# A change to a kernel

A Trainium2 kernel in raw Bass. Each change is traced through the code before it is run; then its result is given, and at the end why.

## The inputs

The reference program's inputs, by name, type and shape:

~~~text
x: float32 [32, 64, 512]
ctx_4096: float32 [32, 64, 512]
fside_Bx32xSxS2_0: float32 [32, 32, 64, 64]
mask_BxSxS2_bk0: bool [32, 64, 64]
g_xattn: float32 [1]
g_ffn: float32 [1]
L0_xattn_Wq: float32 [512, 4096]
L0_xattn_Wk: float32 [512, 4096]
L0_xattn_Wv: float32 [512, 4096]
L0_xattn_Wo: float32 [4096, 512]
L0_ffn_c1_w: float32 [16, 512]
L0_ffn_c2_w: float32 [1792, 16]
L0_ffn_w1: float32 [1792, 512]
L0_ffn_w2t: float32 [1792, 512]
~~~

## The kernel

This version passes the check below. Parts that the changes do not touch are left out, as marked.

~~~python
from contextlib import ExitStack
import numpy as np
import concourse.bass as bass
from concourse import mybir
F32 = mybir.dt.float32
F32R = mybir.dt.float32r
BF16 = mybir.dt.bfloat16
U8 = mybir.dt.uint8
ALU = mybir.AluOpType
ACT = mybir.ActivationFunctionType
AX = mybir.AxisListType
B, S, D, H, DH = 32, 64, 512, 32, 128
INTER, SPARSITY, RANK = 1792, 32, 16
P = 128
PAIRS = B * S // P
HALVES = 2
PPH = PAIRS // HALVES
TB = 512
CH = D // P
SCALE = float(np.float32(1.0) / np.sqrt(np.float32(DH)))
# ... lines 21 to 23 left out
UNITS = ([("k", 0, u) for u in range(4)] + [("v", 0, u) for u in range(16)] +
# ... lines 25 to 27 left out
NU = len(UNITS)
KQ_UNITS = [n for n, u in enumerate(UNITS) if u[0] != "v"]
V_UNITS = [n for n, u in enumerate(UNITS) if u[0] == "v" and u[2] % 2 == 0]
JOBS = sorted([(n, False, i) for i, n in enumerate(KQ_UNITS)] + [(n, True, i) for i, n in enumerate(V_UNITS)])
JOB_OF = {f: r for r, (f, _, _) in enumerate(JOBS)}
XI = {1: 0, 2: 1, 3: 2, 4: 6, 5: 3, 6: 4, 7: 5}
WI = {1: 0, 2: 1, 3: 3, 4: 2, 5: 4, 6: 5, 7: 6}
# ... lines 35 to 37 left out
CHUNK = [(0, 2, 0), (3, 6, 2), (6, 8, 5)]
LN_AT = 4
G = 8
HG = 4
# ... lines 42 to 47 stand in the diff
IB = [(0, 512), (512, 512), (1024, 512), (1536, 256)]
TGRP = [(0, 4), (4, 4), (8, 4), (12, 2)]
X2R = 5
FU = 256
def pieces():
    out = []
    for it in range(1, ITERS):
        for i in range(2):
            out.append(("wo", 2 * it + i, PIECE, PPH * (it - 1) + 3 + 2 * i, "dve", "pool"))
# ... lines 57 to 61 left out
    out += [("w2", n, PIECE, SLOTS + 9, "act", "pool" if n % 2 else "dve") for n in range(7)]
# ... lines 63 to 90 left out
def build(nc, x, ctx_t, bias, mask, gates, wq, wk, wv, wo, c1, c2, w1, w2, out):
    PIECES = pieces()
# ... lines 93 to 98 left out
    for use, b in F_USES:
# ... lines 100 to 106 left out
    with ExitStack() as whole:
        arena_kb = 207
        base = (nc.sbuf_base + 31) // 32 * 32
        whole.enter_context(nc.sbuf_tensor("arena", [P, arena_kb * 256], F32))
        def at(name, shape, dt, kb):
            return nc.alloc_sbuf_tensor_at(name, shape, dt, offset=base + int(kb * 1024))
        def sem(name):
            return whole.enter_context(nc.semaphore(name))
        banks = whole.enter_context(nc.psum_tensor("bank", [P, 8, 512], F32))
        bank = [banks[:, i, :] for i in range(8)]
        ident = at("ident", [P, P], F32, 0)
        mask_add = at("mask_add", [P, PAIRS, S], BF16, 0.5)
# ... lines 119 to 135 left out
        valid = tiny("row_has_key", [P, PAIRS], F32, 64)
# ... lines 137 to 148 left out
        o_c = {c: [at(f"{c}_{i}", [P, TB], F32, 176 + 4 * k + 2 * i) for i in range(2)]
               for k, c in enumerate(("c11", "c22", "c21", "c12"))}
# ... lines 151 to 156 left out
        mask_in = at("mask_in", [P, PAIRS, S], U8, 206)
        kt = [at(f"kt{i}", [P, HG, 2 * TB], F32, (4, 60)[i]) for i in range(2)]
        qt = [at(f"qt{i}", [P, HG, 2 * TB], F32, (20, 76)[i]) for i in range(2)]
        v = [at(f"v{i}", [P, PPH, 2, 2, DH], F32, (36, 92)[i]) for i in range(2)]
        bias_in = [at(f"bias_in{i}", [P, PPH, HG * S], F32, (52, 108)[i]) for i in range(2)]
# ... lines 162 to 176 stand in the diff
        pick = at("selector", [P, INTER], F32, 68)
        first = [at(f"first_max{i}", [P, NBLK, SPARSITY], BF16, 75 + 3.5 * i) for i in range(2)]
        hm = at("h_picked", [P, INTER], F32, 82)
        is_max = at("is_max", [P, NBLK, SPARSITY], BF16, 109)
        w2s = [[at(f"w2_{n}_{i}", [P, PIECE], F32R, kb) for n, kb in zip(("hi", "lo"), q)]
               for i, q in enumerate(((97, 101), (116, 120), (124, 128), (176, 180), (184, 188), (192, 196),
                                      (132, 105)))]
        x2 = [at(f"x1_tile{i}", [P, D], F32, kb) for i, kb in enumerate((136, 138, 140, 112.5, 157))]
        fxn = [at(f"xn{i}", [P, D], F32, kb) for i, kb in enumerate((204, 142))]
        c1s = [at(f"c1_{n}", [P, CH, P], F32R, 144 + 2 * k) for k, n in enumerate(("hi", "lo"))]
# ... lines 187 to 193 stand in the diff
        xfirst_in = [[sem(f"dma_first_tokens{k}_{j}") for j in range(2)] for k in range(2)]
        lnx_in = sem("dma_ln_x")
        xn_out = sem("dma_xn_t")
        o_out = {c: [sem(f"dma_store_{c}_{i}") for i in range(2)] for c in o_c}
# ... lines 198 to 230 left out
        x1_out = [sem(f"dma_x1_store{i}") for i in range(PPH)]
        pe_score = sem("pe_score")
        pe_pt = sem("pe_pt")
        pe_pv = sem("pe_pv")
        pe_wo = sem("pe_wo")
        act_gate = sem("act_gate")
        act_exp = sem("act_exp")
        act_pt = sem("act_pt")
        act_chi = sem("act_chi")
        act_hi = sem("act_hi")
        dve_mask = sem("dve_mask")
        dve_s = sem("dve_s")
        dve_max = sem("dve_max")
        dve_p = sem("dve_p")
        dve_clo = sem("dve_clo")
        dve_wo = sem("dve_wo")
        dve_acc = sem("dve_acc")
        dve_hi = sem("dve_hi")
        dve_lo = sem("dve_lo")
        pool_bm = sem("pool_bm")
# ... lines 251 to 271 left out
        full = slice(None)
# ... lines 273 to 283 left out
        def job_at(r):
            f, is_v, _ = JOBS[r]
            return (f - 2, f - 2, f - 1) if is_v else (f - 2, f - 1, f - 1)
        def job_raw(r):
            _, is_v, i = JOBS[r]
            return vraw[i % 2] if is_v else kraw[i % 2]
        def job_dest(r):
            _, is_v, i = JOBS[r]
            return vw[i // 8][i % 2] if is_v else kw[i % 2]
        def job_raw_in(r):
            _, is_v, i = JOBS[r]
# ... lines 295 to 304 left out
        def dest(kind, i):
# ... lines 306 to 310 left out
            if kind == "w2":
# ... lines 312 to 317 left out
        def source(kind, i):
# ... lines 319 to 322 left out
            t = {"w1": w1, "w2": w2, "c2": c2}[kind]
            return t[:, i * PIECE:min((i + 1) * PIECE, t.shape[1])]
        def dest_free(kind, i):
            if kind == "wo":
# ... lines 327 to 337 stand in the diff
                return [split_done(piece_no[("w2", 5)])]
            return []
        hi_sem = {"dve": dve_hi, "act": act_hi}
        lo_sem = {"dve": dve_lo, "pool": pool_lo}
        def pieces_to(n, column):
            return sum(q[column] == PIECES[n][column] for q in PIECES[:n + 1])
        def hi_done(n):
            return hi_sem[PIECES[n][4]], pieces_to(n, 4)
        def split_done(n):
            return lo_sem[PIECES[n][5]], pieces_to(n, 5)
        def bank_free(use):
# ... lines 349 to 355 stand in the diff
        @block.sync
        def _(sp):
            def load_weights(r):
                f, is_v, i = JOBS[r]
# ... lines 360 to 372 left out
            def load_tokens(i, sub):
                if i < 2:
                    src = ctx_t[i, sub]
                else:
                    sp.wait_ge(xn_out, 16 * PPH * (i - 1))
# ... lines 378 to 402 left out
            def load_kt(it):
# ... lines 404 to 408 left out
                elif it == 1:
                    sp.wait_ge(pe_p[3], NU)
                else:
                    sp.wait_ge(pe_score, PPH // 2 * (it - 1))
                if it == G:
                    for c in o_out:
                        for i in range(2):
                            sp.wait_ge(o_out[c][i], stored(NU - 2 + i))
                sp.dma_start(kt[it % 2][:, :, :], k_d[it].rearrange("p h a t -> p h (a t)"))\
                    .then_inc(kt_in[it % 2], 16)
            def load_qt(it):
                sp.dma_start(qt[it % 2][:, :, :], q_d[it].rearrange("p h a t -> p h (a t)"))\
# ... lines 421 to 427 stand in the diff
                    sp.wait_ge(pe_pv, PPH * (it - 1))
                for h in range(2):
                    for i in range(2):
                        sp.dma_start(v[it % 2][h * S:(h + 1) * S, :, :, i, :].rearrange("k p b d -> k (p b) d"),
                                     v_d[it][:, :, i, h, :].rearrange("p (b k) d -> k (p b) d", b=2))\
                            .then_inc(v_in[it % 2], 16)
            def load_piece(n):
                kind, i, cols = PIECES[n][:3]
                if n >= 2:
                    sp.wait_ge(*split_done(n - 2))
                elif n == 0:
                    sp.wait_ge(pool_wo0, 2)
                else:
                    sp.wait_ge(pe_p[3], NU)
                sp.dma_start(raw[n % 2][:, 0:cols], source(kind, i)).then_inc(raw_in[n % 2], 16)
            def load_x(t):
                if t >= 2:
                    sp.wait_ge(dve_acc, t - 1)
                sp.dma_start(xres[t % 2][:, :], x[t]).then_inc(xres_in[t % 2], 16)
            def store_x1(t):
                sp.wait_ge(dve_acc, t + 1)
                sp.dma_start(x1_d[t], acc[:, t % PPH, :]).then_inc(x1_out[t % PPH], 16)
            def load_x2(t):
# ... lines 451 to 457 stand in the diff
                sp.dma_start(x2[t % X2R][:, :], x1_d[t]).then_inc(x2_in[t % X2R], 16)
            load_weights(0)
            first_tokens(0, 0)
# ... lines 461 to 464 left out
            for n in range(NU):
# ... lines 466 to 553 left out
            for c in o_out:
                for i in range(2):
                    sp.wait_ge(o_out[c][i], stored(NU - 2 + i))
            sp.wait_ge(xn_out, 16 * PAIRS)
        @block.gpsimd
        def _(pool):
            pool.memset(ident[:, :], 0.0).then_inc(pool_own, 1)
# ... lines 561 to 567 left out
            def sums(r):
                w = job_raw(r)
                pool.wait_ge(*job_raw_in(r))
                pool.tensor_tensor(w[:, 5, :], w[:, 0, :], w[:, 3, :], ALU.add).then_inc(pool_own, 1)
                pool.tensor_tensor(w[:, 7, :], w[:, 1, :], w[:, 0, :], ALU.subtract).then_inc(pool_own, 1)
                own[0] += 2
                pool.wait_ge(pool_own, own[0])
                pool.tensor_tensor(w[:, 6, :], w[:, 5, :], w[:, 1, :], ALU.subtract).then_inc(pool_own, 1)
                own[0] += 1
                pool.wait_ge(pool_own, own[0])
                pool.tensor_tensor(w[:, 4, :], w[:, 2, :], w[:, 6, :], ALU.subtract).then_inc(pool_wadd, 1)
            def lo_part(r, part):
                a, b = ((1, 4), (4, 8))[part]
                hi, lo = (t[:, a - 1:b - 1, :, :].rearrange("p a b c -> p a (b c)") for t in job_dest(r))
                pool.wait_ge(act_whi, weight_part(r, part))
                pool.tensor_tensor(lo, job_raw(r)[:, a:b, :], hi.bitcast(F32), ALU.subtract)\
                    .then_inc(pool_wlo, 1)
            def do_rstd(n):
# ... lines 586 to 588 left out
                pool.tensor_scalar(veps[n % 2][:, :], mv[n % 2][:, 1:2], EPS, None, ALU.add)\
# ... lines 590 to 594 left out
            def do_bm(s):
                it, p = divmod(s, PPH)
                if s == 0:
# ... lines 598 to 609 stand in the diff
                hi, lo = dest(kind, i)
                pool.wait_ge(*hi_done(n))
                pool.tensor_tensor(lo, raw[n % 2][:, 0:cols], hi.bitcast(F32), ALU.subtract)\
                    .then_inc(pool_lo, 1)
            def rank(t):
                pool.wait_ge(dve_e, t + 1)
                pool.tensor_tensor(is_max[:, :, :], is_max[:, :, :],
                                   rank_w[:, :].unsqueeze(1).broadcast_to([P, NBLK, SPARSITY]), ALU.mult)\
# ... lines 618 to 624 left out
            for n in range(NU):
                for r in range(2, len(JOBS)):
                    _, a, b = job_at(r)
# ... lines 628 to 634 left out
                t, late = divmod(n - LN_AT, 2)
                if 0 <= t < PAIRS and not late:
                    do_rstd(t)
                for i in range(2):
                    if n == 84 + 3 * i:
                        hi, lo = dest("wo", i)
                        pool.wait_ge(dve_wo0, i + 1)
# ... lines 642 to 652 stand in the diff
                if s == SLOTS - 1:
                    do_rstd(LN + 2)
                if s == SLOTS:
# ... lines 656 to 659 left out
                for n in range(NP):
                    if PIECES[n][3] == s and PIECES[n][5] == "pool":
                        do_lo(n)
            for n in range(NP):
                if PIECES[n][0] == "w2" and PIECES[n][5] == "pool":
# ... lines 665 to 672 left out
        def _(act):
            def hi_part(r, part):
                a, b = ((1, 4), (4, 8))[part]
                hi = job_dest(r)[0][:, a - 1:b - 1, :, :].rearrange("p a b c -> p a (b c)")
# ... lines 677 to 682 left out
                act.activation(hi, job_raw(r)[:, a:b, :], ACT.Copy).then_inc(act_whi, 1)
            def token_hi(i, sub, chunk):
# ... lines 685 to 691 left out
                act.activation(xs[i % 2][0][:, m:m + b - a, :, sub * 256:(sub + 1) * 256],
                               token_raw(i, sub)[:, a:b, :].rearrange("p m (c t) -> p m c t", c=2),
                               ACT.Copy).then_inc(act_xhi, 1)
            def copy_p1(n):
# ... lines 696 to 698 left out
                act.activation(e1[n % 2][:, :], bank[n % 2][:, :], ACT.Copy).then_inc(act_e1, 1)
            def copy_c11(n):
                act.wait_ge(pe_p[2], n + 1)
                if n >= 2:
                    act.wait_ge(o_out["c11"][n % 2], stored(n - 2))
# ... lines 704 to 731 stand in the diff
            token_hi(0, 1, 0)
            hi_part(1, 0)
            copy_p1(0)
# ... lines 735 to 743 left out
            for n in range(NU):
# ... lines 745 to 750 left out
                for r in range(2, len(JOBS)):
                    _, a, b = job_at(r)
# ... lines 753 to 770 left out
            def hi_piece(n):
# ... lines 772 to 775 left out
                act.activation(dest(kind, i)[0], raw[n % 2][:, 0:cols], ACT.Copy).then_inc(act_hi, 1)
            def fx_hi(t):
# ... lines 778 to 781 left out
                act.activation(xft[u % 2][0][:, :, a * P:(a + 1) * P],
                               bank[f_bank[("x", t)]][:, :].rearrange("p (c t) -> p c t", c=CH),
                               ACT.Copy).then_inc(act_fx, 1)
            def sel(t, k):
# ... lines 786 to 789 left out
                act.activation(pick[:, a:a + w], bank[f_bank[("sel", t, k)]][:, 0:w], ACT.Copy)\
                    .then_inc(act_i, 1)
            def ht_hi(t, k):
                a, w = TGRP[k]
                act.wait_ge(pe_ht, 4 * t + k + 1)
                if t:
                    act.wait_ge(pe_ou, 4 * (t - 1) + k + 1)
                act.activation(hmt[0][:, a:a + w, :].rearrange("p a b -> p (a b)"),
# ... lines 798 to 820 stand in the diff
            fx_hi(3)
            act.wait_ge(pe_wo, SLOTS)
            act.wait_ge(dve_acc, PAIRS)
            w2_at = piece_no[("w2", 0)]
# ... lines 825 to 839 left out
        def _(dve):
# ... lines 841 to 849 left out
            def token_sum(i, sub, k):
# ... lines 851 to 860 left out
                dve.tensor_tensor(w[:, o, :], w[:, a, :], w[:, b, :], ALU.subtract).then_inc(dve_t, 1)
                sums_done[0] += 1
            def token_lo(i, sub, chunk):
                a, b, m = CHUNK[chunk]
                dve.wait_ge(act_xhi, token_part(i, sub, chunk))
                hi, lo = (t[:, m:m + b - a, :, sub * 256:(sub + 1) * 256] for t in xs[i % 2])
                dve.tensor_tensor(lo, token_raw(i, sub)[:, a:b, :].rearrange("p m (c t) -> p m c t", c=2),
                                  hi.bitcast(F32), ALU.subtract).then_inc(dve_xlo, 1)
# ... lines 869 to 875 left out
            def ln_norm(n, o, src):
                dve.wait_ge(pool_rstd, n + 1)
                dve.tensor_scalar(o, src, mv[n % 2][:, 0:1], rstd[n % 2][:, :],
                                  ALU.subtract, ALU.mult).then_inc(dve_xn, 1)
# ... lines 880 to 885 left out
            def sum_u2(n):
# ... lines 887 to 890 left out
                dve.tensor_tensor(u2[:, :], bank[2][:, :], e1[n % 2][:, :], ALU.add).then_inc(dve_u2, 1)
            def sum_u3(n):
# ... lines 893 to 896 left out
                dve.tensor_tensor(u3[:, :], bank[3 + n % 2][:, :], u2[:, :], ALU.add).then_inc(dve_u3, 1)
# ... lines 898 to 910 left out
            def token_step(n, k):
                for i, n0 in SET_FROM.items():
                    sub, m = divmod(n - n0, 5)
                    if 0 <= sub < 2:
                        if m < 2:
                            token_sum(i, sub, 2 * m + k)
                        elif m == 2:
                            token_lo(i, sub, k)
                        elif m == 3 and k == 0:
                            token_lo(i, sub, 2)
            def masks():
# ... lines 922 to 924 left out
                dve.tensor_scalar(mask_add[:, :, :], mask_in[:, :, :], -MASKED, MASKED, ALU.mult, ALU.add)\
                    .then_inc(dve_mask, 1)
                dve.tensor_reduce(valid[:, :], mask_in[:, :, :], AX.X, ALU.max).then_inc(dve_mask, 1)
            def scores(s):
                dve.wait_ge(pe_score, s // 2 + 1)
                dve.wait_ge(pool_bm, s + 1)
# ... lines 931 to 940 stand in the diff
                    .then_inc(dve_max, 1)
            def probs(s):
                it, p = divmod(s, PPH)
                tile = PPH * (it // G) + p
# ... lines 945 to 954 stand in the diff
            token_lo(0, 1, 0)
            for sub in range(2):
                token_sum(0, sub, 0)
# ... lines 958 to 966 left out
            for n in range(NU):
# ... lines 968 to 998 left out
            sum_c12(NU - 1)
            def split(n):
                kind, i, cols, _, by_hi, by_lo = PIECES[n]
                hi, lo = dest(kind, i)
                r = raw[n % 2][:, 0:cols]
                if by_hi == "dve":
# ... lines 1005 to 1007 left out
                    dve.tensor_copy(hi, r).then_inc(dve_hi, 1)
                if by_lo == "dve":
                    dve.wait_ge(*hi_done(n))
                    if kind != "c2":
                        dve.tensor_tensor(lo, r, hi.bitcast(F32), ALU.subtract).then_inc(dve_lo, 1)
                        return
                    after(sign_done[0])
                    dve.scalar_tensor_tensor(out=lo, in0=hi.bitcast(F32), scalar=less_hi[:, :],
# ... lines 1016 to 1023 stand in the diff
                dve.wait_ge(pe_wo, s + 1)
                b = bank[WO_BANK[s % 2]][:, :]
                if it % G == 0:
                    if it:
                        dve.wait_ge(x1_out[p], 16)
                    elif s == 0:
                        for c in o_out:
                            for i in range(2):
                                dve.wait_ge(o_out[c][i], stored(NU - 2 + i))
                    dve.tensor_copy(acc[:, p, :], b).then_inc(dve_wo, 1)
                    return
                dve.tensor_tensor(acc[:, p, :], acc[:, p, :], b, ALU.add).then_inc(dve_wo, 1)
                if it % G == G - 1:
                    dve.wait_ge(*loaded(xres_in, tile))
                    dve.wait_ge(dve_wo, s + 1)
                    dve.scalar_tensor_tensor(out=acc[:, p, :], in0=acc[:, p, :], scalar=gate[:, 0:1],
                                             in1=xres[tile % 2][:, :], op0=ALU.mult, op1=ALU.add)\
                        .then_inc(dve_acc, 1)
            def f_stats(ts_):
                for t in ts_:
                    dve.wait_ge(*loaded(x2_in, t))
                    ln_stats(LN + t, x2[t % X2R][:, :])
            def f_norm(ts_):
                for t in ts_:
                    if t >= 2:
                        dve.wait_ge(pe_x, t - 1)
                    elif t == 0:
                        dve.wait_ge(xn_out, 16 * PAIRS)
                    ln_norm(LN + t, fxn[t % 2][:, :], x2[t % X2R][:, :])
# ... lines 1053 to 1059 left out
            def low_rank(u):
                dve.wait_ge(pe_t, u + 1)
                if u >= 2:
                    dve.wait_ge(pe_i, 4 * 2 * (u - 1))
                elif u == 0:
                    dve.wait_ge(pe_wo, SLOTS - PPH)
                b = bank[f_bank[("t", u)]]
                a = link(dve.tensor_copy(ts[u % 2][:, :], b[:, 0:FU]))
                after(a)
                dve.tensor_tensor(ts[u % 2][64:128, :], b[64:128, 0:FU],
                                  ts[u % 2][64:128, :].bitcast(F32), ALU.subtract).then_inc(dve_ft, 1)
# ... lines 1071 to 1094 left out
            def pick_h(t, k):
# ... lines 1096 to 1100 left out
                dve.scalar_tensor_tensor(
                    out=hm[:, a:a + w], in0=bank[f_bank[("h", t, k)]][:, 0:w], scalar=0.0,
                    in1=first[t % 2][:, :, :].rearrange("p a b -> p (a b)")[:, a:a + w],
                    op0=ALU.max, op1=ALU.mult).then_inc(dve_hm, 1)
            def ht_lo(t, k):
                a, w = TGRP[k]
                dve.wait_ge(act_h, 4 * t + k + 1)
                hi, lo = (y[:, a:a + w, :].rearrange("p a b -> p (a b)") for y in hmt)
                dve.tensor_tensor(lo, bank[f_bank[("ht", t, k)]][:, 0:w * P], hi.bitcast(F32), ALU.subtract)\
                    .then_inc(dve_hl, 1)
            def finish(t):
                dve.wait_ge(pe_ou, 4 * t + 4)
                dve.scalar_tensor_tensor(out=x2[t % X2R][:, :], in0=bank[f_bank[("out", t)]][:, :],
                                         scalar=gate[:, 1:2],
# ... lines 1115 to 1158 stand in the diff
                    pick_h(0, 3)
                    block_max(1, 2)
                    block_max(1, 3)
            n = piece_no[("w2", 0)]
            for j in range(PAIRS):
                nxt = j + 1 < PAIRS
                prep = j % 2 == 0 and j + 3 < PAIRS
                if j == 0:
# ... lines 1167 to 1170 left out
                    low_rank(1)
# ... lines 1172 to 1207 left out
        def _(pe):
            def three(o, a, b, first_mm, last_mm, grouped=True):
                pe.matmul(o, a[0], b[0], start=first_mm, stop=False, skip_group_check=not grouped)
                pe.matmul(o, a[0], b[1], start=False, stop=False, skip_group_check=not grouped)
                return pe.matmul(o, a[1], b[0], start=False, stop=last_mm, skip_group_check=not grouped)
            def hi_lo(ts_, *idx):
                return [t[idx] for t in ts_]
            def product(n, m):
                kind, half, u = UNITS[n]
                i = SET_OF[kind, half]
                job = JOB_OF[n] if n in JOB_OF else JOB_OF[n - 1]
                o = bank[{1: n % 2, 2: n % 2, 6: 2, 7: 3 + n % 2, 4: 3 + n % 2, 5: 5 + n % 2, 3: 5 + n % 2}[m]]
                first_of_bank = m in (1, 5, 6, 7)
                tokens, weights = xs[i % 2], job_dest(job)
                if i == 0 and n < 2:
                    pe.wait_ge(dve_xlo, {1: 2, 2: 2, 5: 4, 6: 4, 3: 4, 7: 6, 4: 6}[m])
                elif m == 1:
                    pe.wait_ge(dve_xlo, 6 * (i + 1))
                if m == 1:
                    pe.wait_ge(pool_wlo, weight_part(job, 0))
                    if n >= 2:
                        pe.wait_ge(act_c11, n - 1)
                if m == 2:
                    pe.wait_ge(act_e1, n + 1)
                if m == 6:
                    pe.wait_ge(pool_wlo, weight_part(job, 1))
                    if n:
                        pe.wait_ge(dve_u2, n)
                if m == 7 and n >= 2:
                    pe.wait_ge(dve_c21, n - 1)
                if m == 5 and n >= 2:
                    pe.wait_ge(dve_c12, n - 1)
                if m == 4:
                    pe.wait_ge(dve_u3, n + 1)
                if m == 3:
                    pe.wait_ge(dve_c22, n + 1)
                if kind == "v":
                    for t in range(2):
                        cols = slice((2 * (u % 2) + t) * P, (2 * (u % 2) + t + 1) * P)
                        for c in range(2):
                            mm = three(o[:, t * 256:(t + 1) * 256], hi_lo(tokens, full, XI[m], c, cols),
                                       hi_lo(weights, full, WI[m], c, full),
                                       first_of_bank and t == 0 and c == 0, c == 1, False)
                else:
                    for c in range(2):
                        mm = three(o[:, :], hi_lo(weights, full, WI[m], c, full),
                                   hi_lo(tokens, full, XI[m], c, full), first_of_bank and c == 0, c == 1, False)
                mm.then_inc(pe_p[m], 1)
            def scores(r):
                for s in (2 * r, 2 * r + 1):
                    it, p = divmod(s, PPH)
                    if p == 0:
                        pe.wait_ge(*loaded(kt_in, it))
                        pe.wait_ge(*loaded(qt_in, it))
                    if s == 0:
                        pe.wait_ge(act_xo, PAIRS)
                    if s == 2:
                        pe.wait_ge(act_c11, NU - 1)
                    if r >= 2 and s % 2 == 0:
                        pe.wait_ge(dve_s, 2 * r - 2)
                    for h in range(HG):
                        o = (s % 2 * HG + h) * S
                        for q in range(2):
                            cols = slice(p * P + q * S, p * P + (q + 1) * S)
# ... lines 1272 to 1308 stand in the diff
                if hs[0] == 0:
                    if s == 0:
                        pe.wait_ge(act_c11, NU)
                    elif s == 1:
                        pe.wait_ge(dve_c12, NU)
                    else:
                        pe.wait_ge(dve_wo, s - 1)
                    if s == 0:
                        pe.wait_ge(pool_wo0, 2)
                    elif s % PPH == 0:
# ... lines 1319 to 1325 stand in the diff
            pe.wait_ge(pool_c, 2 + SPARSITY)
            for _ in range(WARM_UP):
                pe.matmul(bank[7][:, 0:P], ident[:, :], ident[:, :], start=True, stop=True)
            for n in range(NU):
                if n == 0:
                    product(0, 1)
                    product(1, 1)
                    product(0, 2)
                    product(1, 2)
                    product(0, 6)
                    product(0, 5)
                    product(0, 7)
                    product(0, 4)
                    continue
                if n > 1:
                    product(n, 1)
                product(n - 1, 3)
                product(n, 6)
                product(n, 7)
                if n > 1:
                    product(n, 2)
                product(n, 5)
                t, late = divmod(n - LN_AT, 2)
                if 0 <= t < PAIRS and late:
                    pe.wait_ge(dve_xn, t + 1)
                    if t:
                        pe.wait_ge(act_xo, t)
                    for c in range(CH):
                        mm = pe.transpose(bank[7][:, c * P:(c + 1) * P], lnxn[:, c * P:(c + 1) * P], ident[:, :])
                    mm.then_inc(pe_xt, 1)
# ... lines 1356 to 1363 stand in the diff
                for c in range(CH):
                    mm = pe.transpose(bank[f_bank[("x", t)]][:, c * P:(c + 1) * P],
                                      fxn[t % 2][:, c * P:(c + 1) * P], ident[:, :])
                mm.then_inc(pe_x, 1)
            def low_rank(u):
                pe.wait_ge(*bank_free(("t", u)))
                pe.wait_ge(dve_fx, 2 * u + 2)
                if u == 0:
                    pe.wait_ge(*split_done(piece_no[("c1", 0)]))
                for c in range(CH):
                    mm = three(bank[f_bank[("t", u)]][:, 0:FU], hi_lo(c1s, full, c, full),
                               hi_lo(xft[u % 2], full, c, full), c == 0, c == CH - 1)
                mm.then_inc(pe_t, 1)
            def selector(t, k):
                u, a = divmod(t, 2)
# ... lines 1379 to 1385 left out
            def hidden(t, k):
# ... lines 1387 to 1393 left out
                for c in range(CH):
                    col = c0 * CH + c * w
                    mm = three(bank[f_bank[("h", t, k)]][:, 0:w],
                               hi_lo(xft[u % 2], full, c, slice(a * P, (a + 1) * P)),
                               hi_lo(w1s, full, slice(col, col + w)), c == 0, c == CH - 1)
                mm.then_inc(pe_h, 1)
            def transpose_h(t, k):
# ... lines 1401 to 1403 left out
                for c in range(a, a + w):
                    mm = pe.transpose(bank[f_bank[("ht", t, k)]][:, (c - a) * P:(c - a + 1) * P],
                                      hm[:, c * P:(c + 1) * P], ident[:, :])
                mm.then_inc(pe_ht, 1)
            def output(t, k):
# ... lines 1409 to 1412 left out
                if t == 0:
                    for n in range(a // 2, (a + w + 1) // 2):
                        pe.wait_ge(*split_done(piece_no[("w2", n)]))
                for c in range(a, a + w):
                    o = (c % 2) * D
# ... lines 1418 to 1438 stand in the diff
            hidden(0, 1)
            for k in range(4):
                selector(1, k)
# ... lines 1442 to 1510 left out
~~~

## The check

Each version is built for the chip and then run in the instruction-level simulator with its race detector on. The run must end, and the outputs must be finite and agree with the reference within bounds. A version can fail by a data race, a semaphore race, a deadlock, NaN or inf, wrong values, a read of memory that it has not written, or a refusal by the build. The simulator fills memory that was never written with NaN and refuses most reads of bytes that still belong to an earlier tile.

## Change 1, to the kernel above

~~~diff
--- before.py
+++ after.py
@@ -42,6 +42,7 @@
 SCORE_BANK, PT_BANK, PV_BANK, WO_BANK = (7, 0), (3, 2), (4, 5), (1, 6)
 ITERS = HALVES * G
 SLOTS = ITERS * PPH
+DUOS = SLOTS // 2
 PIECE = 1024
 IC = INTER // P
 NBLK = INTER // SPARSITY
@@ -162,15 +163,12 @@
         wo_s = [[at(f"wo{i}_{n}", [P, HG, D], F32R, (144, 116)[i] + 8 * k) for k, n in enumerate(("hi", "lo"))]
                 for i in range(2)]
         raw = [at(f"raw{i}", [P, PIECE], F32, (200, 132)[i]) for i in range(2)]
-        pt = [at(f"probs_t{i}", [P, 2, 2, S], F32, 160 + 2 * i) for i in range(2)]
+        pt = at("probs_t", [P, 2, 2, 2, S], F32, 160)
         sc = [at(f"scores{i}", [P, HG, S], F32, 164 + i) for i in range(2)]
-        ex = [at(f"exp{i}", [P, HG, S], F32, 166 + i) for i in range(2)]
-        pb = [at(f"probs{i}", [P, HG, S], F32, 168 + i) for i in range(2)]
-        bm = [at(f"bias_mask{i}", [P, HG, S], F32, 170 + i) for i in range(2)]
         xres = [at(f"x_tile{i}", [P, D], F32, 172 + 2 * i) for i in range(2)]
         acc = at("attn_sum", [P, PPH, D], F32, 176)
-        cxo = [[at(f"attn_t{i}_{n}", [P, HG, P], F32R, 192 + 4 * i + 2 * k) for k, n in enumerate(("hi", "lo"))]
-               for i in range(2)]
+        cxo = [[at(f"attn_t{i}_{n}", [P, HG, P], F32R, kb) for n, kb in zip(("hi", "lo"), q)]
+               for i, q in enumerate(((192, 194), (196, 198), (162, 166), (168, 170)))]
         w1s = [at(f"w1_{n}", [P, CH * INTER], F32R, 4 + 28 * k) for k, n in enumerate(("hi", "lo"))]
         xft = [[at(f"xft{i}_{n}", [P, CH, FU], F32R, (60, 89)[i] + 4 * k) for k, n in enumerate(("hi", "lo"))]
                for i in range(2)]
@@ -187,7 +185,8 @@
         c2s = at("c2_stacked", [P, INTER], F32R, 148)
         ts = [at(f"low_rank_stacked{i}", [P, FU], F32R, 155 + i) for i in range(2)]
         hmt = [at(f"h_picked_t_{n}", [P, IC, P], F32R, 160 + 7 * k) for k, n in enumerate(("hi", "lo"))]
-        values_out = banks[:, PV_BANK[0]:PV_BANK[1] + 1, 0:2 * P].rearrange("p h (r t) -> p h r t", r=2)
+        values_out = [banks[:, PV_BANK[0]:PV_BANK[1] + 1, 2 * P * a:2 * P * (a + 1)]
+                      .rearrange("p h (r t) -> p h r t", r=2) for a in range(2)]
         kraw_in = [sem(f"dma_raw_wkq{i}") for i in range(2)]
         vraw_in = [sem(f"dma_raw_wv{i}") for i in range(2)]
         xraw_in = [sem(f"dma_raw_tokens{i}") for i in range(4)]
@@ -327,11 +326,11 @@
                 it = i // 2
                 return [(pe_wo, PPH * (it - 1))] if it > 1 else [(pe_p[3], NU)]
             if kind == "w1" and i == 0:
-                return [(pe_pv, SLOTS - PPH), (pool_bm, SLOTS - PPH)]
+                return [(pe_pv, SLOTS - PPH), (dve_s, SLOTS - PPH)]
             if kind in ("c1", "c2"):
                 return [(pe_wo, SLOTS - PPH)]
             if kind == "w2" and i == 0:
-                return [(pe_wo, SLOTS), (dve_acc, PAIRS), (pool_bm, SLOTS)]
+                return [(pe_wo, SLOTS), (dve_acc, PAIRS), (dve_s, SLOTS)]
             if kind == "w2" and i == 3:
                 return [(q, 16 * HALVES) for q in x1_out]
             if kind == "w2" and i == 6:
@@ -349,7 +348,9 @@
             b = f_before[use]
             if b is None:
                 bk = f_bank[use]
-                return (dve_s, dve_wo, act_pt, act_pt, dve_clo, dve_clo, dve_wo, dve_s)[bk], SLOTS
+                if bk in PT_BANK:
+                    return act_pt, DUOS
+                return (dve_s, dve_wo, None, None, dve_clo, dve_clo, dve_wo, dve_s)[bk], SLOTS
             if b[0] in ("x", "t", "out"):
                 return {"x": dve_fx, "t": dve_ft, "out": dve_o}[b[0]], b[1] + 1
             return {"sel": act_i, "h": dve_hm, "ht": dve_hl}[b[0]], 4 * b[1] + b[2] + 1
@@ -421,7 +422,7 @@
                     .then_inc(qt_in[it % 2], 16)
             def load_bias(it):
                 if it >= 2:
-                    sp.wait_ge(pool_bm, PPH * (it - 1))
+                    sp.wait_ge(dve_s, PPH * (it - 1))
                 sp.dma_start(bias_in[it % 2][:, :, :], bias[it]).then_inc(bias_sem[it % 2], 16)
             def load_v(it):
                 if it >= 2:
@@ -451,7 +452,7 @@
                 if t >= X2R:
                     sp.wait_ge(out_sem[t % X2R], 16 * (t // X2R))
                 elif t == 3:
-                    sp.wait_ge(pool_bm, SLOTS)
+                    sp.wait_ge(dve_s, SLOTS)
                 elif t == 4:
                     sp.wait_ge(pe_wo, SLOTS - PPH)
                 sp.wait_ge(x1_out[t % PPH], 16 * (t // PPH + 1))
@@ -598,12 +599,9 @@
                     pool.wait_ge(dve_mask, 2)
                 if p == 0:
                     pool.wait_ge(*loaded(bias_sem, it))
-                if s >= 2:
-                    pool.wait_ge(dve_s, s - 1)
                 tile = PPH * (it // G) + p
-                pool.tensor_tensor(
-                    bm[s % 2][:, :, :], bias_in[it % 2][:, p, :].rearrange("p (h k) -> p h k", h=HG),
-                    mask_add[:, tile, :].unsqueeze(1).broadcast_to([P, HG, S]), ALU.add)\
+                b = bias_in[it % 2][:, p, :].rearrange("p (h k) -> p h k", h=HG)
+                pool.tensor_tensor(b, b, mask_add[:, tile, :].unsqueeze(1).broadcast_to([P, HG, S]), ALU.add)\
                     .then_inc(pool_bm, 1)
             def do_lo(n):
                 kind, i, cols = PIECES[n][:3]
@@ -642,11 +640,11 @@
                         pool.tensor_tensor(lo, raw[0][:, :], hi.bitcast(F32), ALU.subtract).then_inc(pool_wo0, 1)
             pool.wait_ge(act_whi, 2 * len(JOBS))
             pool.wait_ge(pool_wlo, 2 * len(JOBS))
-            for s in range(4):
+            for s in range(PPH):
                 do_bm(s)
             for s in range(SLOTS + 5):
-                if s + 4 < SLOTS:
-                    do_bm(s + 4)
+                if s + PPH < SLOTS:
+                    do_bm(s + PPH)
                 if s == SLOTS - 14:
                     do_rstd(LN)
                     do_rstd(LN + 1)
@@ -704,28 +702,26 @@
                 act.activation(o_c["c11"][n % 2][:, :], bank[n % 2][:, :], ACT.Copy).then_inc(act_c11, 1)
             def exps(s):
                 act.wait_ge(dve_max, s + 1)
-                if s >= 2:
-                    act.wait_ge(dve_p, s - 1)
                 for h in range(HG):
-                    e = act.activation(ex[s % 2][:, h, :], sc[s % 2][:, h, :], ACT.Exp,
+                    e = act.activation(sc[s % 2][:, h, :], sc[s % 2][:, h, :], ACT.Exp,
                                        bias=negmax[s % 2][:, h:h + 1], scale=1.0,
                                        accum_out=rsum[s % 2][:, h:h + 1])
                 e.then_inc(act_exp, 1)
-            def probs_t(s):
-                act.wait_ge(pe_pt, s + 1)
-                if s == 0:
+            def probs_t(d):
+                act.wait_ge(pe_pt, d + 1)
+                if d == 0:
                     act.wait_ge(pool_wlo, 2 * len(JOBS))
-                if s >= 2:
-                    act.wait_ge(pe_pv, s - 1)
-                act.activation(pt[s % 2][:, :, :, :].rearrange("p r b q -> p (r b q)"),
-                               bank[PT_BANK[s % 2]][:, 0:2 * P], ACT.Copy).then_inc(act_pt, 1)
+                else:
+                    act.wait_ge(pe_pv, 2 * d)
+                act.activation(pt[:, :, :, :, :].rearrange("p a r b q -> p (a r b q)"),
+                               bank[PT_BANK[d % 2]][:, :], ACT.Copy).then_inc(act_pt, 1)
             def chi(s):
-                act.wait_ge(pe_pv, s + 1)
+                act.wait_ge(pe_pv, 2 * (s // 2) + 2)
                 if s == 0:
                     act.wait_ge(dve_c12, NU)
-                if s >= 2:
-                    act.wait_ge(pe_wo, s - 1)
-                act.activation(cxo[s % 2][0][:, :, :].rearrange("p (r h) t -> p h r t", h=2), values_out,
+                if s >= 4:
+                    act.wait_ge(pe_wo, s - 3)
+                act.activation(cxo[s % 4][0][:, :, :].rearrange("p (r h) t -> p h r t", h=2), values_out[s % 2],
                                ACT.Copy).then_inc(act_chi, 1)
             hi_part(0, 0)
             token_hi(0, 0, 0)
@@ -798,23 +794,30 @@
                                bank[f_bank[("ht", t, k)]][:, 0:w * P], ACT.Copy).then_inc(act_h, 1)
             exps(1)
             probs_t(0)
-            for s in range(SLOTS + 5):
-                if s + 1 < SLOTS:
-                    probs_t(s + 1)
-                if s + 2 < SLOTS:
-                    exps(s + 2)
-                if s < SLOTS:
-                    chi(s)
-                if s == SLOTS - 3:
+            for d in range(DUOS + 3):
+                if d == 0:
+                    exps(2)
+                if d < DUOS:
+                    chi(2 * d)
+                if d == 0:
+                    exps(3)
+                if d < DUOS:
+                    chi(2 * d + 1)
+                if d + 1 < DUOS:
+                    probs_t(d + 1)
+                if d + 2 < DUOS:
+                    exps(2 * d + 4)
+                    exps(2 * d + 5)
+                if d == DUOS - 2:
                     fx_hi(0)
                     fx_hi(1)
-                if s == SLOTS - 1:
+                if d == DUOS - 1:
                     for k in range(4):
                         sel(0, k)
                 for n in range(NP):
-                    if PIECES[n][3] == s and PIECES[n][4] == "act":
+                    if PIECES[n][3] // 2 == d and PIECES[n][0] != "w2" and PIECES[n][4] == "act":
                         hi_piece(n)
-                if s == SLOTS + 3:
+                if d == DUOS + 1:
                     for k in range(4):
                         sel(1, k)
             fx_hi(2)
@@ -931,10 +934,12 @@
                 if s == 0:
                     dve.wait_ge(act_whi, 2 * len(JOBS))
                 if s >= 2:
-                    dve.wait_ge(act_exp, s - 1)
+                    dve.wait_ge(pe_pt, s // 2)
+                it, p = divmod(s, PPH)
                 b = bank[SCORE_BANK[s // 2 % 2]][:, s % 2 * HG * S:(s % 2 + 1) * HG * S]
                 dve.scalar_tensor_tensor(out=sc[s % 2][:, :, :], in0=b.rearrange("p (h k) -> p h k", h=HG),
-                                         scalar=SCALE, in1=bm[s % 2][:, :, :],
+                                         scalar=SCALE,
+                                         in1=bias_in[it % 2][:, p, :].rearrange("p (h k) -> p h k", h=HG),
                                          op0=ALU.mult, op1=ALU.add).then_inc(dve_s, 1)
                 dve.wait_ge(dve_s, s + 1)
                 dve.tensor_reduce(negmax[s % 2][:, :], sc[s % 2][:, :, :], AX.X, ALU.max, negate=True)\
@@ -945,10 +950,8 @@
                 dve.wait_ge(act_exp, s + 1)
                 a = link(dve.reciprocal(rinv[s % 2][:, :], rsum[s % 2][:, :]))
                 after(a)
-                if s >= 2:
-                    dve.wait_ge(pe_pt, s - 1)
                 dve.scalar_tensor_tensor(
-                    out=pb[s % 2][:, :, :], in0=ex[s % 2][:, :, :], scalar=valid[:, tile:tile + 1],
+                    out=sc[s % 2][:, :, :], in0=sc[s % 2][:, :, :], scalar=valid[:, tile:tile + 1],
                     in1=rinv[s % 2][:, :].unsqueeze(2).broadcast_to([P, HG, S]),
                     op0=ALU.mult, op1=ALU.mult).then_inc(dve_p, 1)
             token_lo(0, 0, 0)
@@ -1016,8 +1019,8 @@
                                              in1=r, op0=ALU.mult, op1=ALU.add).then_inc(dve_lo, 1)
             def clo(s):
                 dve.wait_ge(act_chi, s + 1)
-                hi, lo = (t[:, :, :].rearrange("p (r h) t -> p h r t", h=2) for t in cxo[s % 2])
-                dve.tensor_tensor(lo, values_out, hi.bitcast(F32), ALU.subtract).then_inc(dve_clo, 1)
+                hi, lo = (t[:, :, :].rearrange("p (r h) t -> p h r t", h=2) for t in cxo[s % 4])
+                dve.tensor_tensor(lo, values_out[s % 2], hi.bitcast(F32), ALU.subtract).then_inc(dve_clo, 1)
             def add_wo(s):
                 it, p = divmod(s, PPH)
                 tile = PPH * (it // G) + p
@@ -1115,44 +1118,56 @@
                                          in1=x2[t % X2R][:, :], op0=ALU.mult, op1=ALU.add)\
                     .then_inc(dve_o, 1)
             dve.wait_ge(act_gate, 1)
-            scores(2)
-            for s in range(SLOTS + 5):
-                if 0 <= s - 2 < SLOTS:
-                    add_wo(s - 2)
-                if s + 2 < SLOTS:
-                    probs(s + 2)
-                if s < SLOTS:
-                    clo(s)
-                if s + 3 < SLOTS:
-                    scores(s + 3)
-                if s == SLOTS - 3:
+            for d in range(DUOS + 3):
+                if 0 <= 2 * d - 3 < SLOTS:
+                    add_wo(2 * d - 3)
+                if d == 0:
+                    scores(2)
+                if d < DUOS:
+                    clo(2 * d)
+                if d == 0:
+                    scores(3)
+                    clo(1)
+                    probs(2)
+                    probs(3)
+                if d + 2 < DUOS:
+                    scores(2 * d + 4)
+                if 0 < d < DUOS:
+                    clo(2 * d + 1)
+                if d + 2 < DUOS:
+                    scores(2 * d + 5)
+                    probs(2 * d + 4)
+                if 0 <= 2 * d - 2 < SLOTS:
+                    add_wo(2 * d - 2)
+                if d + 2 < DUOS:
+                    probs(2 * d + 5)
+                if d == DUOS - 2:
                     fx_lo(0)
                     fx_lo(1)
-                if s == SLOTS - 2:
+                if d == DUOS - 1:
                     low_rank(0)
                 for n in range(NP):
-                    if PIECES[n][3] == s:
+                    if PIECES[n][3] // 2 == d and PIECES[n][0] != "w2":
                         split(n)
-                if s in (SLOTS - 16, SLOTS - 15):
-                    f_stats((s - SLOTS + 16,))
-                if s in (SLOTS - 13, SLOTS - 12):
-                    f_norm((s - SLOTS + 13,))
-                if s in (SLOTS - 2, SLOTS - 1):
-                    f_stats((s - SLOTS + 4,))
-                if s == SLOTS - 1:
+                if d == DUOS - 8:
+                    f_stats((0, 1))
+                if d == DUOS - 6:
+                    f_norm((0, 1))
+                if d == DUOS - 1:
+                    f_stats((2, 3))
                     for k in range(4):
                         block_max(0, k)
                     mark_max(0)
                     f_norm((2,))
-                if s == SLOTS:
+                if d == DUOS:
                     f_norm((3,))
                     block_rank(0)
-                if s == SLOTS + 1:
                     first_max(0)
                     pick_h(0, 0)
                     pick_h(0, 1)
                     fx_lo(2)
                     fx_lo(3)
+                if d == DUOS + 1:
                     block_max(1, 0)
                     block_max(1, 1)
                     pick_h(0, 2)
@@ -1272,37 +1287,39 @@
                             mm = pe.matmul(bank[SCORE_BANK[r % 2]][q * S:(q + 1) * S, o:o + S],
                                            qt[it % 2][:, h, cols], kt[it % 2][:, h, cols], start=True, stop=True)
                 mm.then_inc(pe_score, 1)
-            def probs_t(s):
-                pe.wait_ge(dve_p, s + 1)
-                if s == 0:
+            def probs_t(d):
+                pe.wait_ge(dve_p, 2 * d + 2)
+                if d == 0:
                     pe.wait_ge(dve_c21, NU - 1)
-                if s == 1:
+                elif d == 1:
                     pe.wait_ge(dve_u2, NU)
-                if s >= 2:
-                    pe.wait_ge(act_pt, s - 1)
-                for r in range(2):
-                    mm = pe.transpose(bank[PT_BANK[s % 2]][:, r * P:(r + 1) * P],
-                                      pb[s % 2][:, 2 * r:2 * r + 2, :].rearrange("p h k -> p (h k)"), ident[:, :])
+                else:
+                    pe.wait_ge(act_pt, d - 1)
+                for a in range(2):
+                    for r in range(2):
+                        o = (2 * a + r) * P
+                        mm = pe.transpose(bank[PT_BANK[d % 2]][:, o:o + P],
+                                          sc[a][:, 2 * r:2 * r + 2, :].rearrange("p h k -> p (h k)"), ident[:, :])
                 mm.then_inc(pe_pt, 1)
             def attend(s):
                 it, p = divmod(s, PPH)
-                pe.wait_ge(act_pt, s + 1)
+                pe.wait_ge(act_pt, s // 2 + 1)
                 if p == 0:
                     pe.wait_ge(v_in[it % 2], 64 * (it // 2 + 1))
                 if s == 0:
                     pe.wait_ge(dve_c12, NU - 1)
                     pe.wait_ge(dve_c21, NU)
-                else:
+                elif s % 2 == 0:
                     pe.wait_ge(dve_clo, s)
                 for b in range(2):
                     for r in range(2):
-                        o = (2 * r + b) * S
+                        o = (s % 2 * 4 + 2 * r + b) * S
                         for i in range(4):
                             a, h = divmod(i, 2)
                             keys = slice(h * S, (h + 1) * S)
                             dims = slice(a * S, (a + 1) * S)
                             mm = pe.matmul(bank[PV_BANK[h]][dims, o:o + S], v[it % 2][keys, p, b, r, dims],
-                                           pt[s % 2][keys, r, b, :], start=True, stop=True)
+                                           pt[keys, s % 2, r, b, :], start=True, stop=True)
                 mm.then_inc(pe_pv, 1)
             def project_out(s, hs):
                 it = s // PPH
@@ -1319,7 +1336,7 @@
                         pe.wait_ge(*split_done(piece_no[("wo", 2 * it + 1)]))
                     pe.wait_ge(dve_clo, s + 1)
                 for h in hs:
-                    mm = three(bank[WO_BANK[s % 2]][:, :], hi_lo(cxo[s % 2], full, h, full),
+                    mm = three(bank[WO_BANK[s % 2]][:, :], hi_lo(cxo[s % 4], full, h, full),
                                hi_lo(wo_s[it % 2], full, h, full), h == 0, h == HG - 1)
                 if hs[-1] == HG - 1:
                     mm.then_inc(pe_wo, 1)
@@ -1356,8 +1373,9 @@
                 if n >= NU - 2:
                     scores(n - NU + 2)
                 product(n, 4)
+            product(NU - 1, 3)
             probs_t(0)
-            product(NU - 1, 3)
+            scores(2)
             def f_transpose_x(t):
                 pe.wait_ge(*bank_free(("x", t)))
                 pe.wait_ge(dve_xn, LN + t + 1)
@@ -1418,21 +1436,26 @@
                     mm = three(bank[f_bank[("out", t)]][:, :], hi_lo(hmt, full, c, full),
                                hi_lo(w2s[c // 2], full, slice(o, o + D)), c == 0, c == IC - 1)
                 mm.then_inc(pe_ou, 1)
-            for s in range(SLOTS + 1):
-                if s + 1 < SLOTS:
-                    probs_t(s + 1)
-                if s < SLOTS:
-                    attend(s)
-                if s % 2 and s + 3 < SLOTS:
-                    scores((s + 3) // 2)
-                if s:
-                    project_out(s - 1, range(HG))
-                if s == SLOTS - 3:
+            for d in range(DUOS + 1):
+                if d < DUOS:
+                    attend(2 * d)
+                    attend(2 * d + 1)
+                if d and d + 2 < DUOS:
+                    scores(d + 2)
+                if d == 0:
+                    project_out(0, range(HG))
+                if d + 1 < DUOS:
+                    probs_t(d + 1)
+                if d > 1:
+                    project_out(2 * d - 2, range(HG))
+                if d == DUOS - 1:
+                    low_rank(0)
+                if d:
+                    project_out(2 * d - 1, range(HG))
+                if d == DUOS - 2:
                     f_transpose_x(0)
                     f_transpose_x(1)
-                if s == SLOTS - 2:
-                    low_rank(0)
-                if s == SLOTS - 1:
+                if d == DUOS - 1:
                     for k in range(4):
                         selector(0, k)
             hidden(0, 0)
~~~

### Trace

1. The hunks, in order:
- `DUOS = 64` (SLOTS = 16 × 8 = 128).
- SBUF: one `pt` of 2 KiB at 160. `ex`, `pb` and `bm` are dropped. `cxo` becomes four pairs; the new ones sit at (162,166) and (168,170).
- `values_out` becomes two column halves of banks 4 and 5.
- `dest_free`, `load_bias` and `load_x2` wait on `dve_s` instead of `pool_bm`. `bank_free` uses `act_pt, DUOS` for banks 2 and 3.
- Pool adds the mask in place in `bias_in`, eight slots ahead.
- ACT: `exps` in place in `sc`, `probs_t` per duo, `chi` over four buffers, a duo loop.
- DVE: `scores` waits on `pe_pt`, `probs` in place, `clo` over four buffers, a duo loop with tail work regrouped.
- PE: transposes and attention per duo, `scores(2)` moved before the loop, a new loop.

2. Space. `pt` is 8 × 64 × 4 = 2048 B, 160 to 162. `cxo[2]` takes 162-164 and 166-168, `sc` 164-166, `cxo[3]` 168-172, `xres` 172-176. Nothing overlaps. `hmt` (160-174) comes later; its writers follow `act.wait_ge(pe_wo, SLOTS)`, if the omitted ACT tail calls `ht_hi` after that line. The earlier owners of 160-172 are left out; ACT's first write of `pt` still waits for `pool_wlo, 2 * len(JOBS)`.

3. Can Pool spoil a bias tile? Slot 16 is it=2 and reuses `bias_in[0]`. `load_bias(2)` waits for `dve_s` 8, so slots 0 to 7 have been read. Pool waits for that load at p=0, and DVE `scores(16)` waits for `pool_bm` 17. The last use of `bias_in[0]` is slot 119, and w1 waits for `dve_s` 120. `x2[3]` waits for 128. This closes.

4. Is `sc` overwritten early? `scores(2)` and `scores(3)` wait for `pe_pt` 1, which PE posts after transposing both `sc[0]` and `sc[1]`. `scores(4)` waits for 2. PE `probs_t(d)` waits for `dve_p` 2d+2, `probs(s)` for `act_exp` s+1, and `exps(s)` for `dve_max` s+1. `negmax`, `rsum` and `rinv` ride the same chain. Input and output coincide element for element, so the partial-overlap hazard of the Vector page does not arise.

5. `pt`. Transpose column (2a+r)·128 ends at 512, exactly one bank. The copy order is a, r, b, q, and `pt[keys, s % 2, r, b, :]` reads it so. ACT `probs_t(d)` waits for `pe_pv` 2d, which retires both readers of duo d−1. PE waits for `act_pt` d−1 before rewriting bank d%2; at d=1 bank 2 is covered by `dve_u2, NU`.

6. `cxo` rotation. `chi(4)` waits for `pe_wo` 1, so slot 0 has been projected. `chi(127)` waits for 124, so slot 123 has been. `clo(s)` follows `act_chi` s+1. All reads use `s % 4`. This closes.

7. Banks 4 and 5. `attend(2d)` waits for `dve_clo` 2d, and both halves are written before `chi` passes `pe_pv` 2d+2. PE is therefore never in these banks beside a reader. But are ACT and DVE kept apart? At d=0 `exps(3)` stands between `chi(0)` and `chi(1)`, and it needs `scores(3)`, which DVE issues after `clo(0)`. At d≥1 `chi(2d+1)` follows `chi(2d)` directly while `clo(2d)` starts on `act_chi` 2d+1. Both then read banks 4 and 5 in different columns, unordered. The Trainium skill's PSUM page says even two reads by ScalarE and VectorE on one bank and quadrant collide on silicon. For the check, they are two reads of disjoint bytes, with no value hazard between them. Whether the detector counts a read pair is not shown. This remains a risk.

8. Start-up. PE posts `pe_pt` 1 on `dve_p` 2, then `scores(2)` needs `dve_s` 2. DVE runs `scores(2)`; ACT runs `exps(2)` and `chi(0)`; DVE runs `clo(0)` and `scores(3)`; ACT runs `exps(3)` and `chi(1)`; DVE runs `clo(1)`, `probs(2)` and `probs(3)`. PE does `project_out(0)` on `dve_clo` 1, then `probs_t(1)` on `dve_p` 4. DVE `scores(4)` has `pe_score` 3 and `pe_pt` 2. This advances. The prologue calls of `probs(0)` and `probs(1)` are left out.

9. Middle trip, d=2. PE: `attend(4)` on `dve_clo` 4, `attend(5)`, `scores(4)` on `dve_s` 6, `probs_t(3)` on `dve_p` 8, `project_out(2)` on `dve_wo` 1, `project_out(3)` on `dve_wo` 2. DVE supplied `probs(7)` and `add_wo(0)` at d=1 and gives `add_wo(1)` at the start of d=2. Its `add_wo(2)` needs `pe_wo` 3, from a projection that precedes any wait on it. No cycle.

10. Pool against pieces. At Pool slot s the mask count is s+9. DVE at d=s//2 needs at most s+6 before its `split`. wo for it=1 is split at d=1 and d=2, and `project_out(8)` comes at d=5. Pool blocks at s=8(it−1) for `load_bias(it)`, which needs `dve_s` 8(it−1), reached two duos earlier. Sync's interleaving is left out.

11. Tail at d=62 and d=63. `f_transpose_x(0)` follows `scores(63)`, issued at d=61, so `kt[1]` is dead before `xft[0]` is written. `fx_lo` at d=62 feeds PE `low_rank(0)` at d=63, after `project_out(124)`. `add_wo(123)` and `add_wo(124)` permit projections 125 and 126.

12. Tail at d=64. DVE does `add_wo(125)` and `add_wo(126)`, then `f_norm((3,))`, `block_rank(0)`, `first_max(0)`, `pick_h(0, 0)`, `pick_h(0, 1)`, `fx_lo(2)` and `fx_lo(3)`. `add_wo(127)` comes only at d=65, from `2 * d - 3`. Formerly it preceded `pick_h(0, 0)`. Does `hidden(0, 0)`, or any use before `fx_lo(3)`, wait for `dve_wo` 128? It does only if its first bank is 1 or 6. Then PE would wait for `add_wo(127)` and DVE for `pe_h` or `act_fx`: a deadlock. The `F_USES` table is left out, so the step stays conditional. If those uses lie in banks 0, 2, 3, 4, 5 and 7, the order runs.

13. ACT at d=63 runs `sel(0, k)` before pieces whose slot is 126. A c2 piece with ACT as its hi engine there would block; the piece slots are left out.

14. Weighing. Every buffer merge closes by a printed wait. The riskiest new access is the in-place rewrite of `sc`, closed by `dve.wait_ge(pe_pt, s // 2)`. Two risks remain: the bank table in step 12 (deadlock) and the unordered read pair in step 7 (bank conflict). Neither is established for the check by printed lines, so the forecast is a narrow pass.

Verdict before the run: it passes the check (chance of passing: 52 in 100).

### Result

The version failed with a data race.

~~~text
PsumBankConflict: PSUM bank conflict (core 0): DVE READ(bank) and the earlier Activation READ(bank) both use PSUM bank 4, partitions 0-31, and nothing orders them: the earlier instruction is Activation instruction #423 and engine DVE is only synchronized with Activation instructions through #422.
Prior Instruction I-4085 : ACT Activation wait:S[pe_pv]>=4 out=[dt.float32r@attn_t3_hi_137_set:[[512, 128], [128, 2], [256, 2], [1, 128]]] in=[dt.float32@bank_set+2304:[[4096, 128], [512, 2], [1, 256]], 0, 1, 0] func=ActivationFunctionType.Copy  update:S[act_chi]++1
Current Instruction I-7772 : DVE TensorTensor wait:S[act_chi]>=3 out=[dt.float32r@attn_t2_lo_136_set:[[512, 128], [128, 2], [256, 2], [1, 128]]] in=[dt.float32@bank_set+2048:[[4096, 128], [512, 2], [1, 256]], dt.float32@attn_t2_hi_135_set:[[512, 128], [128, 2], [256, 2], [1, 128]]] op=AluOpType.subtract  update:S[dve_clo]++1
~~~

## Trying a fix

Step 7 found it. The prior instruction, waiting for `pe_pv` 4 and writing `attn_t3_hi`, is `chi(3)`; the current one, writing `attn_t2_lo` on `act_chi` 3, is `clo(2)`. A repair must order both ACT reads before the first DVE read of each duo, without blocking `exps(3)` at start-up.

~~~diff
--- before.py
+++ after.py
@@ -1019,5 +1019,5 @@
                                              in1=r, op0=ALU.mult, op1=ALU.add).then_inc(dve_lo, 1)
             def clo(s):
-                dve.wait_ge(act_chi, s + 1)
+                dve.wait_ge(act_chi, 2 * (s // 2) + 2)
                 hi, lo = (t[:, :, :].rearrange("p (r h) t -> p h r t", h=2) for t in cxo[s % 4])
                 dve.tensor_tensor(lo, values_out[s % 2], hi.bitcast(F32), ALU.subtract).then_inc(dve_clo, 1)
@@ -1124,8 +1124,8 @@
                 if d == 0:
                     scores(2)
+                    scores(3)
                 if d < DUOS:
                     clo(2 * d)
                 if d == 0:
-                    scores(3)
                     clo(1)
                     probs(2)
~~~

Both `chi` reads of a duo now precede its `clo` reads, and `attend` of the next duo still waits for `dve_clo`. The start-up cycle is avoided because `scores(3)` needs only `pe_pt` 1. Later, `chi(2d+1)` needs `pe_wo` 2d-2, supplied on the trip before. The regrouped tail was not reached by the failed run, so steps 12 and 13, with their left-out bank table and slots, remain the main risk. Chance of passing: 72 in 100.

The patched version passed the check.

The run confirms that the new wait orders both ScalarE reads of a duo before its VectorE reads and that the late tail ends; it was not run on a chip. This cures the fault and keeps the change. It gives up `clo(0)` running before `exps(3)`. The forecast's "needs only `pe_pt` 1" is false: `scores(3)` also waits for `pe_score` 2 and `pool_bm` 4. Its "must" is too strong as well: a wait for `dve_clo` 2d+1 in front of `chi(2d+1)` would also order the pair, with the VectorE read first; that form was not run. The hoist of `scores(3)` was not tested alone.

## Why change 1 failed

The Trainium skill's PSUM page decides the case: ScalarE and VectorE may not use one bank and quadrant unordered, and this includes read against read and disjoint columns. Before the change, `pe.wait_ge(dve_clo, s)` stood in `attend(s)` for every s above 0, and `chi(s)` waited for `pe_pv` s+1, so each `chi(s)` came after `clo(s-1)`.

On a chip. The results would be at risk wherever the two reads overlap in time: the PSUM page measured such overlapping read pairs raising `PSUM_COLLISION` and returning mostly wrong data. This kernel on a chip was not run.

The trace in hindsight. Step 7 found the exact pair and then discounted it: "two reads of disjoint bytes, with no value hazard between them". That measured safety by bytes, while the page it cited measures by bank and quadrant. Lines `act.wait_ge(pe_pv, 2 * (s // 2) + 2)` and `elif s % 2 == 0:`, with the unchanged `dve.wait_ge(act_chi, s + 1)`, show, before any run, that no wait orders the pair from d=1 on.

Step 14 repeated the error by calling the pair not established and ranking it level with a deadlock that rested on an unseen bank table. Its sentence that the riskiest new access is the in-place rewrite of `sc` was also false: that rewrite is ordered, and the shared reads of banks 4 and 5 are not.

The suspicions of steps 12 and 13 did not come about. The patched version has the same late `add_wo(127)` and the same ACT order with `sel(0, k)`, and it ended. Step 10 has a slip: `dve_s` 8(it−1) is reached by `scores(8·it−9)` at d=4·it−7, which is three duos before Pool's slot 8(it−1) at d=4·it−4, not two. It errs on the safe side and changes nothing.

To carry over. When a change alters which engines use a PSUM bank, or thins the waits between them, check that any two accesses of one bank and quadrant by different engines among TensorE, ScalarE and VectorE are ordered, in either order. Count by bank and quadrant, reads included, since disjoint columns do not help.
